# A change to a kernel

A Trainium2 kernel in raw Bass. Each change is traced through the code before it is run; then its result is given, and at the end why.

## The inputs

From the reference program:

~~~python
kernel_name = 'mk_gps_d2_gnn_r32_3f1f0d'
~~~

The reference program's inputs, by name, type and shape:

~~~text
x: float32 [3125, 256]
src: int32 [50000]
dst: int32 [50000]
edge_attr_64: float32 [50000, 64]
edge_weight: float32 [50000]
L0_gnn_weight: float32 [320, 256]
L0_gnn_bias: float32 [256]
L0_mix_w_qkv: float32 [768, 256, 5]
L0_mix_bn_gamma: float32 [768]
L0_mix_bn_beta: float32 [768]
L0_mix_w_dw: float32 [768, 1, 5]
L0_mix_w_pw: float32 [768, 32, 1]
L0_mix_w_res: float32 [256, 512, 1]
L0_mix_b_res: float32 [256]
L0_ffn_router_w: float32 [8, 256]
L0_ffn_w1: float32 [8, 682, 256]
L0_ffn_w2: float32 [8, 256, 682]
L0_ffn_w3: float32 [8, 682, 256]
L1_gnn_W1: float32 [256, 256]
L1_gnn_b1: float32 [256]
L1_gnn_W2: float32 [256, 256]
L1_gnn_b2: float32 [256]
L1_mix_Wq: float32 [256, 256]
L1_mix_bq: float32 [256]
L1_mix_Wk: float32 [256, 256]
L1_mix_bk: float32 [256]
L1_mix_Wv: float32 [256, 256]
L1_mix_bv: float32 [256]
L1_mix_Wo: float32 [256, 256]
L1_mix_bo: float32 [256]
L1_mix_W1: float32 [256, 1024]
L1_mix_b1: float32 [1024]
L1_mix_W2: float32 [1024, 256]
L1_mix_b2: float32 [256]
L1_mix_ln1_g: float32 [256]
L1_mix_ln1_b: float32 [256]
L1_mix_ln2_g: float32 [256]
L1_mix_ln2_b: float32 [256]
L1_ffn_gate_w: float32 [256, 16]
L1_ffn_gate_b: float32 [16]
L1_ffn_w1: float32 [16, 256, 512]
L1_ffn_b1: float32 [16, 512]
L1_ffn_w2: float32 [16, 512, 256]
L1_ffn_b2: float32 [16, 256]
L1_ffn_gamma: float32 [256]
L1_ffn_beta: float32 [256]
~~~

## The kernel

This version passes the check below. Parts that the changes do not touch are left out, as marked.

~~~python
import math
from contextlib import ExitStack
import concourse.bass as bass
from concourse import mybir
F32 = mybir.dt.float32
I32 = mybir.dt.int32
BF16 = mybir.dt.bfloat16
ALU = mybir.AluOpType
ACT = mybir.ActivationFunctionType
AX_X = mybir.AxisListType.X
P = 128
N = 3125
D = 256
DE = 64
E = 50000
NT = -(-N // P)
NTAIL = N - (NT - 1) * P
NPAD = NT * P
GE = 7
EG = -(-E // (GE * P))
ET = EG * GE
# ... lines 22 to 25 left out
RING = 3
# ... lines 27 to 35 left out
CH0 = C0 // P
GRP = 16
GT = 5
NG = NT // GT
GN = GT * P
# ... lines 41 to 46 left out
E0, E1, H1 = 8, 16, 512
# ... lines 48 to 51 left out
    def __init__(self, eng, sem, base=0):
        self.eng, self.sem, self.base, self.n = eng, sem, base, 0
    def did(self, ins):
        ins.then_inc(self.sem, 1)
        self.n += 1
    def settle(self):
        self.eng.wait_ge(self.sem, self.base + self.n)
    def step(self, ins):
        self.did(ins)
        self.settle()
class Memory:
    def __init__(self, nc, ctx, tag):
        self.nc, self.ctx, self.tag, self.sems = nc, ctx, tag, []
    def sb(self, name, shape, dt=F32):
        return self.ctx.enter_context(self.nc.sbuf_tensor(f"{self.tag}_{name}", shape, dt))
    def ps(self, name, shape, dt=F32):
        return self.ctx.enter_context(self.nc.psum_tensor(f"{self.tag}_{name}", shape, dt))
    def sem(self, name):
        if not self.sems:
            self.ctx.callback(self.release)
        self.sems.append(self.nc.alloc_semaphore(f"{self.tag}_{name}"))
        return self.sems[-1]
# ... lines 74 to 76 left out
def row(v):
    return v.rearrange("(a n) -> a n", a=1).to_broadcast([P, v.shape[0]])
# ... lines 79 to 88 left out
class Constants:
    def __init__(self, nc, ctx):
        m = Memory(nc, ctx, "const")
        self.ident = m.sb("ident", [P, P])
        self.before = m.sb("before", [P, P])
        self.ones = m.sb("ones", [P, P])
        self.valid = m.sb("valid", [P, NT])
        self.part = m.sb("part", [P, 1])
        self.zero = m.sb("zero", [P, D + DE + 1])
        built = m.sem("built")
        with nc.Block() as block:
            @block.gpsimd
            def _(pool):
# ... lines 102 to 105 left out
                pool.iota(self.part[:, :], pattern=[[0, 1]], base=0, channel_multiplier=1,
                          allow_small_or_imprecise_dtypes=True).then_inc(built, 1)
                pool.wait_ge(built, 5)
                pool.affine_select(out=self.ident[:, :], in_=self.ident[:, :], compare_op=ALU.not_equal, fill=1.0,
                                   base=0, pattern=[[-1, P]], channel_multiplier=1).then_inc(built, 1)
                pool.affine_select(out=self.before[:, :], in_=self.before[:, :], compare_op=ALU.is_ge, fill=1.0,
                                   base=0, pattern=[[-1, P]], channel_multiplier=1).then_inc(built, 1)
                pool.affine_select(out=self.valid[:, :], in_=self.valid[:, :], compare_op=ALU.is_ge, fill=0.0,
# ... lines 114 to 125 stand in the diff
    for t in range(0, ROWS // P, 9):
        eng.dma_start(flat[:, t:t + 9, :], const.zero[:, 0:width].unsqueeze(1).to_broadcast([P, 9, width])).then_inc(cleared, 16)
def clear_unused(eng, const, rows, cleared):
    for k in range(2):
        eng.dma_start(rows[k * NPAD + N:(k + 1) * NPAD, :], const.zero[0:NPAD - N, 0:D]).then_inc(cleared, 16)
def load_nodes(sp, x, X, cleared, loaded):
# ... lines 132 to 134 left out
    sp.wait_ge(cleared, 1)
# ... lines 136 to 140 left out
        stats = m.sb("stats", [P, NT * 6]) if measured is None else measured
# ... lines 142 to 145 left out
        chain, var_ready, root_ready = m.sem("chain"), m.sem("var_ready"), m.sem("root_ready")
        tile_ready, rows_ready = m.sem("tile_ready"), m.sem("rows_ready")
        row_stored = [m.sem(f"row_stored{k}") for k in range(2)]
        squared = m.sem("squared")
# ... lines 150 to 155 left out
        block = ctx.enter_context(nc.Block())
# ... lines 157 to 211 left out
            def _(pe):
                for e in groups:
                    edge_sums.products(pe, e)
            if add is None:
                @block.gpsimd
                def _(pool):
                    for e in range(groups[0] + 2, min(groups[-1] + 3, EG)):
                        edge_sums.gather(pool, e)
# ... lines 220 to 222 left out
            def _(pool):
                pool.wait_ge(affine_loaded, 32)
                for g in range(NG):
                    for e in beside[g]:
                        if e + 2 < EG:
                            edge_sums.gather(pool, e + 2)
                    x = add[:, g * GT * D:(g + 1) * GT * D].rearrange("p (n d) -> p n d", d=D)
                    pool.tensor_tensor(x, x, beta_row[:, :].unsqueeze(1).to_broadcast([P, GT, D]), ALU.add)\
                        .then_inc(add_ready, 1)
# ... lines 232 to 301 left out
    def __init__(self, nc, ctx, x, X, x_loaded, fills, unused, unused_cleared):
        m = Memory(nc, ctx, "edges")
        self.nodes, self.fills, self.unused = (x, X, x_loaded), fills, (unused, unused_cleared)
        self.src = m.sb("src", [P, ET], I32)
        self.dst = m.sb("dst", [P, ET])
        self.weight = m.sb("weight", [P, ET])
        self.rel = m.sb("rel", [P, ET])
        self.step = m.sb("step", [P, EG])
        self.node = m.sb("node", [P, P])
        self.apart = m.sb("apart", [P, P])
        self.row_at = m.sb("row_at", [1, EG], I32)
        self.strays = m.sb("strays", [1, 1], I32)
# ... lines 314 to 319 left out
        base, fits, pads, row_f = m.sb("base", [P, EG]), m.sb("fits", [P, ET]), m.sb("pads", [P, ET]), m.sb("row_f", [P, EG])
# ... lines 321 to 329 left out
        loaded, made, chain = m.sem("loaded"), m.sem("made"), m.sem("chain")
        floated, based, counted, totalled = m.sem("floated"), m.sem("based"), m.sem("counted"), m.sem("totalled")
        hot, summed, root, rooted = m.sem("hot"), m.sem("summed"), m.sem("root"), m.sem("rooted")
        split, joined, tail_cleared = m.sem("split"), m.sem("joined"), m.sem("tail_cleared")
        stats = m.sb("stats", [P, NT * 6])
        mean, var, dev, rstd, norm_out, sumsq = (m.sb(n, [P, NT]) for n in ("mean", "var", "dev", "rstd", "norm_out", "sumsq"))
        square = m.sb("square", [P, D])
        norm, inv, short, sq, poly, above, below, tmp = (
            m.sb(n, [P, NT]) for n in ("norm", "inv", "short", "sq", "poly", "above", "below", "tmp"))
        var_ready, root_ready, tile_ready, squared = (m.sem(n) for n in ("var_ready", "root_ready", "tile_ready", "squared"))
        norm_ready, stored = m.sem("norm_ready"), m.sem("stored")
        scaled = [m.sem(f"scaled{k}") for k in range(2)]
        floored, norm_rooted, argued, logged = (m.sem(n) for n in ("floored", "norm_rooted", "argued", "logged"))
        by_dve = 3
        block = ctx.enter_context(nc.Block())
        st = stats[:, :].rearrange("p (i s) -> p i s", s=6)
        @block.sync
        def _(sp):
            for to, of in ((self.src, src), (dst_i, dst), (self.weight, weight)):
                sp.dma_start(to[:, :], of).then_inc(loaded, 16)
            x, X, x_loaded = self.nodes
            load_nodes(sp, x, X, tail_cleared, x_loaded)
            for g in range(NG):
                if g < by_dve:
                    sp.wait_ge(scaled[0], (g + 1) * GT)
                else:
                    sp.wait_ge(scaled[1], (g + 1 - by_dve) * GT)
                sp.dma_start(table[g * GT * P:(g + 1) * GT * P, :].rearrange("(n p) d -> p n d", p=P),
                             ready_rows[:, g * GT * D:(g + 1) * GT * D].rearrange("p (n d) -> p n d", d=D)).then_inc(stored, 16)
        @block.gpsimd
        def _(pool):
            pool.iota(self.node[:, :], pattern=[[1, P]], base=0, channel_multiplier=0,
                      allow_small_or_imprecise_dtypes=True).then_inc(made, 1)
            pool.iota(self.apart[:, :], pattern=[[-1, P]], base=0, channel_multiplier=1,
                      allow_small_or_imprecise_dtypes=True).then_inc(made, 1)
            pool.iota(digit[:, :], pattern=[[1, LOW], [0, HB]], base=0, channel_multiplier=0,
                      allow_small_or_imprecise_dtypes=True).then_inc(made, 1)
            pool.affine_select(out=first[:, :], in_=const.ones[:, :], compare_op=ALU.is_ge, fill=0.0,
                               base=0, pattern=[[0, P]], channel_multiplier=-1).then_inc(made, 1)
            pool.wait_ge(stored, NG * 16)
            edge_sums.gather(pool, 0)
# ... lines 371 to 533 left out
def sum_strays(nc, tag, edges, table, sums, cleared, width, weighted, edge_rows=None):
    with ExitStack() as ctx:
        m = Memory(nc, ctx, f"{tag}_all")
        acc = m.sb("acc", [P, NT * width])
        columns = m.sb("columns", [P, NT * P])
        index = m.sb("index", [P, 1], I32)
        message, onehot = m.sb("message", [P, width]), m.sb("onehot", [P, P])
        partial = m.ps("partial", [P, 512])
        ready, indexed, gathered, featured, marked, used, added, taken, asked, stored, fitting, begun = (
            m.sem(n) for n in ("ready", "indexed", "gathered", "featured", "marked", "used", "added", "taken", "asked",
                               "stored", "fitting", "begun"))
        block = ctx.enter_context(nc.Block())
# ... lines 546 to 548 left out
        def _(pool):
            with pool.If(strays(pool) <= 0):
                pool.sem_inc(fitting, 1)
            with pool.Else():
                pool.iota(columns[:, :], pattern=[[1, NT * P]], base=0, channel_multiplier=0,
                          allow_small_or_imprecise_dtypes=True).then_inc(ready, 1)
                pool.wait_ge(ready, 2)
                with pool.Fori(0, ET) as t:
                    pool.wait_ge(indexed, t + 1)
                    pool.sem_inc(asked, 1)
                    pool.indirect_dma_start(out=message[:, 0:D], out_offset=None, in_=table,
                                            in_offset=bass.IndirectOffsetOnAxis(ap=index[:, 0:1], axis=0)).then_inc(gathered, 16)
        @block.scalar
        def _(act):
            with act.If(strays(act) <= 0):
                act.sem_inc(fitting, 1)
            with act.Else():
                with act.Fori(0, ET) as t:
                    act.wait_ge(taken, t + 1)
                    act.copy(index[:, 0:1], edges.src[:, bass.ds(t, 1)]).then_inc(indexed, 1)
# ... lines 569 to 584 left out
        def _(dve):
            with dve.If(strays(dve) <= 0):
                dve.sem_inc(fitting, 1)
            with dve.Else():
# ... lines 589 to 591 left out
                with dve.Fori(0, ET) as t:
                    with dve.Fori(0, NT) as w:
# ... lines 594 to 605 left out
                        dve.tensor_tensor(to, to, partial[:, 0:width], ALU.add).then_inc(added, 1)
        @block.tensor
        def _(pe):
            with pe.If(strays(pe) <= 0):
                pe.sem_inc(fitting, 1)
            with pe.Else():
                pe.wait_ge(ready, 2)
                pe.sem_inc(used, 1)
                pe.sem_inc(taken, 1)
                with pe.Fori(0, ET) as t:
# ... lines 616 to 618 left out
                    pe.sem_inc(begun, 1)
                    with pe.Fori(0, NT) as w:
                        j = t * NT + w
                        pe.wait_ge(marked, j + 1)
                        pe.wait_ge(added, j + 1)
                        pe.matmul(partial[:, 0:width], onehot[:, :], message[:, :], start=True, stop=True).then_inc(used, 1)
# ... lines 625 to 636 stand in the diff
        self.gathered, self.featured = ([m.sem(f"{n}{k}") for k in range(RING)] for n in ("gathered", "featured"))
        self.counting, self.marked, self.shifted, self.used, self.moved, self.stored, self.asked = (
            m.sem(n) for n in ("counting", "marked", "shifted", "used", "moved", "stored", "asked"))
    def slot(self, buf, g, size):
# ... lines 641 to 644 left out
    def held(self, g):
        return self.span[:, (g % 2) * self.width:(g % 2 + 1) * self.width]
    def gather(self, pool, g):
        if g >= RING:
            pool.wait_ge(self.used, g - RING + 1)
        to, w = self.slot(self.message, g, self.width), self.width
        for k in range(GE):
            t = g * GE + k
            pool.sem_inc(self.asked, 1)
# ... lines 654 to 701 left out
        msg, hot, to = self.slot(self.message, g, w), self.slot(self.onehot, g, P), self.partial[:, 0:w]
# ... lines 703 to 720 left out
    def finish(self, sp):
        sp.wait_ge(self.stored, EG * 16)
# ... lines 723 to 728 left out
        weight = m.sb("weight", [P, 2 * C0])
        rows = m.sb("rows", [P, GT * D])
        turned = m.sb("turned", [P, 2 * GN])
        p_turn = m.ps("p_turn", [P, 1024])
        p_out = [m.ps(f"p_out{k}", [P, 1024]) for k in range(2)]
        loaded, scaled, turning, kept, made, stored = (
            m.sem(n) for n in ("loaded", "scaled", "turning", "kept", "made", "stored"))
        block = ctx.enter_context(nc.Block())
        beside = spread(groups, 3 * NG)
        @block.gpsimd
        def _(pool):
            for g in range(groups[0] + 1, groups[-1] + 2):
                edge_sums.gather(pool, g)
        @block.sync
        def _(sp):
            sp.dma_start(weight[:, :], w).then_inc(loaded, 16)
            edge_sums.feed(sp, groups)
# ... lines 746 to 824 left out
        sums, norms = m.sb("sums", [P, 4]), m.sb("norms", [P, 4])
        size, least, inv, a, b = (m.sb(n, [P, 1]) for n in ("size", "least", "inv", "a", "b"))
# ... lines 827 to 832 left out
        loaded, cleared, chain, dwed, act_chain = (m.sem(n) for n in ("loaded", "cleared", "chain", "dwed", "act_chain"))
# ... lines 834 to 840 left out
        block = ctx.enter_context(nc.Block())
# ... lines 842 to 851 left out
        def _(sp):
            for to, of in ((gamma_c, gamma), (beta_c, beta)):
                sp.dma_start(to[:, :], of).then_inc(bn_loaded, 16)
            sp.dma_start(taps[:, :], w_dw).then_inc(loaded, 16)
            sp.wait_ge(cleared, 1)
            for b_ in range(4):
                sp.dma_start(blocks[32 * b_:32 * b_ + 32, :].rearrange("i (q b o) -> i q b o", b=4, o=32)[:, :, b_, :],
                             w_pw[b_, :, :].rearrange("i (q o) -> i q o", o=32)).then_inc(loaded, 16)
            for to, of in ((r_w, w_res), (r_b, row(b_res))):
                sp.dma_start(to[:, :], of).then_inc(res_loaded, 16)
            load_more(sp)
            edge_sums.feed(sp, groups)
            edge_sums.finish(sp)
        @block.gpsimd
        def _(pool):
            for g in range(groups[0] + 1, EG):
                edge_sums.gather(pool, g)
# ... lines 869 to 1053 left out
def load_graph_weights(sp, g_w, g_b, gw, gbias, loaded):
    sp.dma_start(g_w[:, 0:2 * D].rearrange("p (k d) -> p k d", d=D),
# ... lines 1056 to 1062 stand in the diff
        acc = m.sb("acc", [P, NT * AW])
        aggT = [m.sb(f"aggT{k}", [P, 3 * P]) for k in range(3)]
        g_out = [m.sb(f"g_out{k}", [P, D]) for k in range(2)]
        deg, root, norm_in, ntmp = (m.sb(n, [P, NT]) for n in ("deg", "root", "norm_in", "ntmp"))
        sq, norm, inv, tmp = (m.sb(n, [P, NT]) for n in ("sq", "norm", "inv", "tmp"))
        p_turn, p_out = ([m.ps(f"{n}{k}", [P, 512]) for k in range(2)] for n in ("p_turn", "p_out"))
        chain, deg_ready, deg_rooted = (m.sem(n) for n in ("chain", "deg_ready", "deg_rooted"))
        loaded = [m.sem(f"loaded{g}") for g in range(NG)]
        floored, rooted, known, tanhed, inv_ready = (m.sem(n) for n in ("floored", "rooted", "known", "tanhed", "inv_ready"))
        filled = m.sem("filled")
        bent, summed = m.sem("bent"), m.sem("summed")
        turned, kept, made, taken, outed = (m.sem(n) for n in ("turned", "kept", "made", "taken", "outed"))
        block = ctx.enter_context(nc.Block())
        counts = acc[:, :].rearrange("p (i a) -> p i a", a=AW)[:, :, AW - 1]
        @block.sync
        def _(sp):
# ... lines 1079 to 1084 stand in the diff
                pool.wait_ge(bent, (g + 1) * GT)
                x = X[:, g * GT * D:(g + 1) * GT * D]
                pool.tensor_tensor(x, x, FT[:, g * GT * D:(g + 1) * GT * D], ALU.add).then_inc(summed, 1)
        @block.scalar
        def _(act):
            def bend(i):
                act.activation(FT[:, i * D:(i + 1) * D], FT[:, i * D:(i + 1) * D], ACT.Copy, scale=inv[:, i:i + 1]).then_inc(bent, 1)
            act.wait_ge(floored, 1)
            act.activation(norm[:, :], sq[:, :], ACT.Sqrt).then_inc(rooted, 1)
            act.wait_ge(known, 1)
# ... lines 1095 to 1189 left out
    parts = ((0, GT), (GT, 16), (16, NT))
# ... lines 1191 to 1197 left out
        stats = m.sb("stats", [P, NT * 6])
# ... lines 1199 to 1201 left out
        kw_loaded, kb_loaded, more_loaded, taken, stored = (
            m.sem(n) for n in ("kw_loaded", "kb_loaded", "more_loaded", "taken", "stored"))
        loaded = [m.sem(f"loaded{k}") for k in range(3)]
        chain, var_ready, root_ready, shift_ready, normed = (
            m.sem(n) for n in ("chain", "var_ready", "root_ready", "shift_ready", "normed"))
        turned, kept, kv_made, cut, exped, k_ready, summed = (
            m.sem(n) for n in ("turned", "kept", "kv_made", "cut", "exped", "k_ready", "summed"))
        block = ctx.enter_context(nc.Block())
# ... lines 1210 to 1236 left out
        def _(pool):
            pool.wait_ge(stored, NG * 16)
            for e in range(0, groups[-1] + 2):
                edge_sums.gather(pool, e)
# ... lines 1241 to 1409 left out
        chain, q_made, cut, exped, q_ready, summed, o_ready, turned, kept, made, taken, headed = (
            m.sem(n) for n in ("chain", "q_made", "cut", "exped", "q_ready", "summed", "o_ready", "turned",
                               "kept", "made", "taken", "headed"))
        block = ctx.enter_context(nc.Block())
# ... lines 1414 to 1416 left out
        def _(sp):
            edge_sums.feed(sp, groups)
        @block.gpsimd
        def _(pool):
            for e in range(groups[0] + 1, groups[-1] + 2):
                edge_sums.gather(pool, e)
# ... lines 1423 to 1557 left out
        stats = [measured, m.sb("stats", [P, NT * 6])]
# ... lines 1559 to 1563 left out
        loaded, chain, turned, kept, h_made, h_ready, made, taken = (
            m.sem(n) for n in ("loaded", "chain", "turned", "kept", "h_made", "h_ready", "made", "taken"))
# ... lines 1566 to 1568 left out
        block = ctx.enter_context(nc.Block())
# ... lines 1570 to 1573 left out
        def _(sp):
            for k, (g_, n_) in enumerate((norm_in, norm_out)):
                sp.dma_start(gamma[k][:, :], row(g_)).then_inc(rows_loaded, 16)
                sp.dma_start(beta[k][:, :], row(n_)).then_inc(rows_loaded, 16)
            sp.dma_start(b1_[:, :], b1).then_inc(loaded, 16)
            sp.dma_start(b2_[:, :], row(b2)).then_inc(loaded, 16)
            edge_sums.feed(sp, groups)
            edge_sums.finish(sp)
        @block.gpsimd
        def _(pool):
            for e in range(groups[0] + 1, EG):
                edge_sums.gather(pool, e)
# ... lines 1586 to 1755 left out
def neighbour_rows(nc, const, sums, table, XNT, X, gw, g_bias, stats):
    spans = ((0, 5), (5, 10), (10, 15), (15, 20), (20, 23), (23, 25))
    with ExitStack() as ctx:
        m = Memory(nc, ctx, "side")
        gb, gb2 = m.sb("gb", [P, D]), m.sb("gb2", [P, D])
        acc, xn = m.sb("acc", [P, NT * D]), m.sb("xn", [P, NT * D])
        uT = [m.sb(f"uT{k}", [P, D]) for k in range(3)]
        square, sumsq = m.sb("square", [P, D]), m.sb("sumsq", [P, NT])
        inv, tmp, sq = m.sb("inv", [P, NT]), m.sb("tmp", [P, NT]), m.sb("sq", [P, NT])
# ... lines 1765 to 1773 stand in the diff
            return buf[:, g * GT * D:(g + 1) * GT * D].rearrange("p (i d) -> p i d", d=D)
        @block.sync
        def _(sp):
            for g in range(NG):
                sp.dma_start(rows_of(acc, g), sums[g * GT * P:(g + 1) * GT * P, :].rearrange("(i p) d -> p i d", p=P))\
                    .then_inc(loaded[g], 16)
            for to, k in ((gb, 0), (gb2, 1)):
                sp.dma_start(to[:, :], row(g_bias[k, :])).then_inc(gb_loaded, 16)
        @block.scalar
        def _(act):
# ... lines 1784 to 1786 left out
            def keep(i):
                act.wait_ge(turned, i + 1)
# ... lines 1789 to 1791 left out
            def square_up(i):
                if i:
                    act.wait_ge(squared, i)
                act.activation(square[:, :], acc[:, i * D:(i + 1) * D], ACT.Square, accum_out=sumsq[:, i:i + 1]).then_inc(squared, 1)
            def root(s):
# ... lines 1797 to 1807 stand in the diff
                    square_up(i)
                root(s)
            kept_to = 0
            for s, (a, b) in enumerate(spans):
# ... lines 1812 to 1830 stand in the diff
            ts, tt, stt = dve.tensor_scalar, dve.tensor_tensor, dve.scalar_tensor_tensor
            def stage(g):
                dve.wait_ge(loaded[g], 32)
                u, a = (t[:, g * GT * D:(g + 1) * GT * D] for t in (xn, acc))
                stt(out=u, in0=u, scalar=1.0, in1=a, op0=ALU.add, op1=ALU.mult).then_inc(staged, 1)
            def bend(s):
# ... lines 1837 to 1839 left out
                dve.wait_ge(staged, min(s, NG - 1) + 1)
                tt(nb.rearrange("p (i d) -> p i d", d=D), p_o[s % 2][:, 0:(b - a) * D].rearrange("p (i d) -> p i d", d=D),
                   gb[:, :].unsqueeze(1).to_broadcast([P, b - a, D]), ALU.add).then_inc(taken, 1)
                dve.wait_ge(taken, s + 1)
                stt(out=nb, in0=nb, scalar=0.2, in1=nb, op0=ALU.mult, op1=ALU.max).then_inc(bent, 1)
            def scales(s):
                a, b = spans[s]
                dve.wait_ge(squared, b)
                c.step(ts(sq[:, a:b], sumsq[:, a:b], 1e-24, None, ALU.max))
                dve.sem_inc(floored, 1)
# ... lines 1850 to 1865 stand in the diff
            dve.wait_ge(gb_loaded, 32)
            c.step(tt(gb[:, :], gb[:, :], gb2[:, :], ALU.add))
            for s in range(len(spans)):
                bend(s)
                if s + 2 < NG:
# ... lines 1871 to 1880 stand in the diff
            def turn(i):
                pe.wait_ge(staged, i // GT + 1)
# ... lines 1883 to 1887 left out
                mm.then_inc(turned, 1)
            turn(0)
            turn(1)
            for s, (a, b) in enumerate(spans):
                if s > 1:
                    pe.wait_ge(taken, s - 1)
                for i in range(a, b):
                    to = p_o[s % 2][:, (i - a) * D:(i - a + 1) * D]
# ... lines 1896 to 1899 left out
                    for h in range(2):
                        mm = pe.matmul(to, uT[i % 3][:, h * P:(h + 1) * P],
                                       gw[:, (2 + h) * D:(3 + h) * D], start=False, stop=(h == 1))
                    mm.then_inc(made, 1)
# ... lines 1904 to 1925 stand in the diff
        first, second = self.first, self.second
        c.step(tt(second[:, :], second[:, :], first[:, :], ALU.subtract))
        if not biased:
            c.step(tt(three(self.logit), three(self.logit), first[:, :].unsqueeze(2).to_broadcast([P, NT, self.ne]), ALU.subtract))
        dve.sem_inc(asked, 1)
# ... lines 1931 to 1935 left out
        else:
# ... lines 1937 to 1943 left out
            c.step(tt(self.gate[0][:, :], total[:, :], first[:, :], ALU.mult))
    def exponentials(self, act, asked, exped, biased):
        act.wait_ge(asked, 1)
# ... lines 1947 to 1953 stand in the diff
        down_too = ne == E0
        weight, bias_row, loaded, logit, first, second = (
            self.weight, self.bias_row, self.loaded, self.logit, self.first, self.second)
        XN = m.sb("XN", [P, NT * D])
        stats = m.sb("stats", [P, NT * 6]) if measured is None else measured
        mean, rstd = self.mean, self.rstd
        var, tmp = m.sb("var", [P, NT]), m.sb("tmp", [P, NT])
        turned = [m.sb(f"turned{k}", [P, 4 * P]) for k in range(2)]
        logitT = [m.sb(f"logitT{k}", [ne, 2 * P]) for k in range(2)]
        taken_to = 0
        def in_rows(size, dt=F32):
# ... lines 1965 to 1967 left out
            part = XN[:, first_one:taken_to]
# ... lines 1969 to 1972 left out
        number, base, size, until = (m.sb(n, [P, ne]) for n in ("number", "base", "size", "until"))
        size_i = m.sb("size_i", [P, ne], I32)
        slot, slot_i, part_i = m.sb("slot", [P, 2 * NT]), m.sb("slot_i", [P, 2 * NT], I32), m.sb("part_i", [P, 2 * NT], I32)
        lane, tile, code = (m.sb(n, [P, 2 * NT], BF16) for n in ("lane", "tile", "code"))
        if down_too:
            lanes, places = in_rows(P * HT, BF16), in_rows(tj * HT, BF16)
        else:
            lanes, places = m.sb("lanes", [P, P * HT], BF16), m.sb("places", [P, tj * HT], BF16)
# ... lines 1981 to 1993 stand in the diff
        counted, ranked, numbered, named, marked, listed = (
            m.sem(n) for n in ("counted", "ranked", "numbered", "named", "marked", "listed"))
        block = ctx.enter_context(nc.Block())
        three = lambda b: b[:, :].rearrange("p (i e) -> p i e", e=ne)
        over = lambda b: b[:, :].unsqueeze(2).to_broadcast([P, NT, ne])
        by_tile = lambda b: b.rearrange("p (s t) -> p s t", t=HT)
# ... lines 2000 to 2003 left out
        st = stats[:, :].rearrange("p (i s) -> p i s", s=6)
        def width(j):
            return min(2, NT - 2 * j)
# ... lines 2007 to 2021 stand in the diff
            for g in range(NG):
# ... lines 2023 to 2032 stand in the diff
            c = Chain(dve, chain)
# ... lines 2034 to 2047 left out
            c.step(dve.reciprocal(rstd[:, :], tmp[:, :]))
            refine(c, rstd, var, tmp)
# ... lines 2050 to 2058 stand in the diff
                c.step(tt(three(logit), p_back[:, 0:W].rearrange("p (i e) -> p i e", e=ne),
                          bias_row[:, :].unsqueeze(1).to_broadcast([P, NT, ne]), ALU.add))
            for k, (of, top) in enumerate(((logit, first), (work, second))):
# ... lines 2062 to 2072 left out
            dve.sem_inc(counted, 1)
# ... lines 2074 to 2091 left out
            dve.sem_inc(numbered, 1)
# ... lines 2093 to 2097 left out
            c.step(tt(ends_of, ends_of, big[:, :].unsqueeze(1).to_broadcast([P, 2, 1]), ALU.add))
            c.step(dve.tensor_copy(slot_i[:, :], slot[:, :]))
            c.step(ts(part_i[:, :], slot_i[:, :], P - 1, None, ALU.bitwise_and))
# ... lines 2101 to 2107 stand in the diff
                    dve.wait_ge(listed, u - 1)
                if u:
# ... lines 2110 to 2113 left out
                tt(by_tile(on_tile[u % 2][:, tj * HT:]), by_tile(here[:, :]), of(code, tj), ALU.mult).then_inc(marked, 1)
# ... lines 2115 to 2128 left out
        def _(act):
            def keep(j):
                w = width(j)
                act.wait_ge(turning, j + 1)
# ... lines 2133 to 2136 left out
            def keep_logits(j):
                w = width(j)
                act.wait_ge(made, j + 1)
# ... lines 2140 to 2145 stand in the diff
            for j in range(NP):
                if j + 1 < NP:
# ... lines 2148 to 2150 left out
        def _(pe):
            def turn(j):
                pe.wait_ge(tile_ready, 2 * j + width(j))
# ... lines 2154 to 2158 left out
                mm.then_inc(turning, 1)
# ... lines 2160 to 2194 left out
HC = 6
HM = (HC - 1) * P
HR = H0 - HM
HB0 = 64
HJ = HB0 + HR
U0 = 2 * (2 * HM + HJ)
# ... lines 2201 to 2209 left out
        x_turned, x_kept, up_copied, h_made, silued, h_ready, made = (
            m.sem(n) for n in ("x_turned", "x_kept", "up_copied", "h_made", "silued", "h_ready", "made"))
        kept = [m.sem(f"kept{k}") for k in range(2)]
        x_loaded = [m.sem(f"x_loaded{k}") for k in range(2)]
        stored = [m.sem(f"stored{k}") for k in range(2)]
        asked, chain, asked_exp, exped = (m.sem(n) for n in ("asked", "chain", "asked_exp", "exped"))
        block = ctx.enter_context(nc.Block())
        steps = routing.tiles // 2
        pieces = ((0, 2 * HM), (2 * HM, U0))
# ... lines 2219 to 2296 left out
        def _(act):
            with act.Fori(0, steps) as r:
                for k in range(2):
                    act.wait_ge(h_made, (r * 2 + k + 1) * 2)
                    act.wait_ge(h_ready, r * 2 + k)
                    act.activation(gate_h[:, 0:HM], p_h[k][:, 0:HM], ACT.Silu).then_inc(silued, 1)
                    act.activation(gate_h[0:HR, HM:HM + P], p_h[k][0:HR, 2 * HM:2 * HM + P], ACT.Silu).then_inc(silued, 1)
            routing.exponentials(act, asked_exp, exped, biased=False)
# ... lines 2305 to 2350 left out
        loaded, x_turned, x_kept, up_copied, h_made, h_ready, made, kept = (
            m.sem(n) for n in ("loaded", "x_turned", "x_kept", "up_copied", "h_made", "h_ready", "made", "kept"))
        x_loaded = [m.sem(f"x_loaded{k}") for k in range(2)]
        stored = [m.sem(f"stored{k}") for k in range(2)]
# ... lines 2355 to 2360 left out
        def _(sp):
            sp.dma_start(up_b[:, :], b1).then_inc(loaded, 16)
            sp.dma_start(down_b[:, :], row(b2)).then_inc(loaded, 16)
# ... lines 2364 to 2475 left out
        def _(sp):
            if base is not None:
                for g in range(NG):
                    sp.dma_start(to[:, g * GT * D:(g + 1) * GT * D].rearrange("p (i d) -> p i d", d=D),
                                 base[g * GT * P:(g + 1) * GT * P, :].rearrange("(i p) d -> p i d", p=P)).then_inc(based, 16)
            sp.wait_ge(cleared, 64)
            for g in range(NG):
                load(sp, g, 0)
        @block.scalar
        def _(act):
            act.wait_ge(cleared, 64)
            for g in range(NG):
                load(act, g, 1)
# ... lines 2489 to 2550 left out
        def _(pool):
            pool.wait_ge(beta_loaded, 16)
            for g in range(NG):
                pool.tensor_tensor(group(XB, g), group(X, g), beta_row[:, :].unsqueeze(1).to_broadcast([P, GT, D]),
                                   ALU.add).then_inc(added, 1)
# ... lines 2556 to 2624 left out
            def scale(n):
                a, b = parts[n]
                root_, rstd_, var_ = root[:, a:b], rstd[:, a:b], var[:, a:b]
                dve.wait_ge(root_ready, n + 1)
                c.step(dve.reciprocal(rstd_, root_))
                refine(c, rstd_, var_, root_)
                for i in range(a, b):
                    if i % GT == 0:
                        dve.wait_ge(added, i // GT + 1)
                    stt(out=tile(Z, i), in0=tile(Z, i), scalar=rstd[:, i:i + 1], in1=tile(XB, i),
                        op0=ALU.mult, op1=ALU.add).then_inc(finished, 1)
# ... lines 2636 to 2647 left out
def build(nc, a, out):
    def scratch(name, rows):
        return nc.dram_tensor(name, [rows, D], F32).ap()
    with ExitStack() as ctx:
        const = Constants(nc, ctx)
        m = Memory(nc, ctx, "main")
        X = m.sb("X", [P, NT * D])
# ... lines 2655 to 2660 stand in the diff
        cleared = [m.sem(f"cleared{k}") for k in range(2)]
        table0, table1 = scratch("table0", NPAD), scratch("table1", NPAD)
# ... lines 2663 to 2695 stand in the diff
            w1, w2 = p.sb("w1", [P, 2 * FF]), p.sb("w2", [P, FF // P * D])
            qw, ow, ob, qb = p.sb("qw", [P, 2 * D]), p.sb("ow", [P, 2 * D]), p.sb("ob", [P, D]), p.sb("qb", [P, 2])
            XNT, kv, heads = p.sb("XNT", [P, 2 * NPAD]), p.sb("kv", [P, 2 * (P + 1)]), p.sb("heads", [P, 2 * HW])
            more = [(qw[:, :], a["m1_q"]), (qb[:, :], a["m1_q_b"]), (ow[:, :], a["m1_o"]), (ob[:, :], row(a["m1_o_b"])),
                    (w1[:, :], a["m1_w1"]), (w2[:, :], a["m1_w2"]), (gw[:, :], a["g1_w"])]
            with ExitStack() as inner:
# ... lines 2702 to 2706 left out
                feed_forward(nc, const, XN, X, w1, w2, a["m1_b1"], a["m1_b2"], (a["m1_g1"], a["m1_n1"]),
                             (a["m1_g2"], a["m1_n2"]), row_stats, edge_sums, beside[2])
            sum_strays(nc, "agg1", edges, table1, sums1, cleared[1], D, True)
# ... lines 2710 to 2727 stand in the diff
    k, n = w.shape
# ... lines 2729 to 2783 left out
~~~

## The check

Each version is built for the chip and then run in the instruction-level simulator with its race detector on. The run must end, and the outputs must be finite and agree with the reference within bounds. A version can fail by a data race, a semaphore race, a deadlock, NaN or inf, wrong values, a read of memory that it has not written, or a refusal by the build. The simulator fills memory that was never written with NaN and refuses most reads of bytes that still belong to an earlier tile.

## Change 1, to the kernel above

~~~diff
--- before.py
+++ after.py
@@ -114,12 +114,6 @@
                                    base=N - 1, pattern=[[-P, NT]], channel_multiplier=-1).then_inc(built, 1)
                 pool.memset(self.zero[:, :], 0.0).then_inc(built, 1)
                 pool.wait_ge(built, 9)
-def start_loads(nc, pieces, loaded):
-    with nc.Block() as block:
-        @block.scalar
-        def _(act):
-            for to, of in pieces:
-                act.dma_start(to, of).then_inc(loaded, 16)
 def clear_sums(eng, const, sums, cleared):
     flat = sums.rearrange("(t p) d -> p t d", p=P)
     width = sums.shape[1]
@@ -625,12 +619,12 @@
                     pe.wait_ge(used, (t + 1) * NT + 1)
                     pe.sem_inc(taken, 1)
 class EdgeSums:
-    def __init__(self, nc, ctx, tag, edges, table, sums, cleared, width, weighted, edge_rows=None):
+    def __init__(self, nc, ctx, tag, edges, table, sums, cleared, width, weighted, edge_rows=None, onehot=None):
         m = Memory(nc, ctx, tag)
         self.edges, self.table, self.sums, self.cleared = edges, table, sums, cleared
         self.width, self.weighted, self.edge_rows = width, weighted, edge_rows
         self.message = m.sb("message", [P, RING * GE * width])
-        self.onehot = m.sb("onehot", [P, RING * GE * P])
+        self.onehot = m.sb("onehot", [P, RING * GE * P]) if onehot is None else onehot
         self.shift = m.sb("shift", [P, RING * P])
         self.span = m.sb("span", [P, 2 * width])
         self.partial = m.ps("partial", [P, 512])
@@ -1056,7 +1050,7 @@
                  gw[0:2 * P, :].rearrange("(k p) d -> p k d", p=P)).then_inc(loaded, 16)
     sp.dma_start(g_w[0:DE, 2 * D:3 * D], gw[2 * P:, :]).then_inc(loaded, 16)
     sp.dma_start(g_b[:, :], row(gbias)).then_inc(loaded, 16)
-def graph_rows(nc, const, sums, X, FT, sumsq, g_w, g_b, w_loaded, stats):
+def graph_rows(nc, const, sums, X, FT, sumsq, g_w, g_b, w_loaded, stats, behind):
     AW = D + DE + 1
     with ExitStack() as ctx:
         m = Memory(nc, ctx, "graph")
@@ -1079,6 +1073,10 @@
             for g in range(NG):
                 sp.dma_start(acc[:, g * GT * AW:(g + 1) * GT * AW].rearrange("p (i a) -> p i a", a=AW),
                              sums[g * GT * P:(g + 1) * GT * P, :].rearrange("(i p) a -> p i a", p=P)).then_inc(loaded[g], 16)
+            parts, landed = behind
+            sp.wait_ge(loaded[1], 16)
+            for to, of in parts:
+                sp.dma_start(to, of).then_inc(landed, 16)
         @block.gpsimd
         def _(pool):
             for g in range(NG):
@@ -1765,9 +1763,8 @@
         p_t = [m.ps(f"p_t{k}", [P, 512]) for k in range(2)]
         p_o = [m.ps(f"p_o{k}", [P, 3 * 512]) for k in range(2)]
         loaded = [m.sem(f"loaded{g}") for g in range(NG)]
-        chain, staged, turned, kept, made, taken, bent, squared, floored, rooted, known, scaled, added = (
-            m.sem(n) for n in ("chain", "staged", "turned", "kept", "made", "taken", "bent", "squared", "floored", "rooted",
-                               "known", "scaled", "added"))
+        chain, staged, turned, kept, made, taken, bent, squared, floored, rooted = (
+            m.sem(n) for n in ("chain", "staged", "turned", "kept", "made", "taken", "bent", "squared", "floored", "rooted"))
         gb_loaded = m.sem("gb_loaded")
         block = ctx.enter_context(nc.Block())
         def rows_of(buf, g):
@@ -1797,11 +1794,6 @@
                 a, b = spans[s]
                 act.wait_ge(floored, s + 1)
                 act.activation(tmp[:, a:b], sq[:, a:b], ACT.Sqrt).then_inc(rooted, 1)
-            def scale(s):
-                act.wait_ge(known, s + 1)
-                for i in range(*spans[s]):
-                    y = acc[:, i * D:(i + 1) * D]
-                    act.activation(y, y, ACT.Copy, scale=inv[:, i:i + 1]).then_inc(scaled, 1)
             def after(s):
                 act.wait_ge(bent, s + 1)
                 for i in range(*spans[s]):
@@ -1812,19 +1804,9 @@
                 while kept_to < min(b + 2, NT):
                     keep(kept_to)
                     kept_to += 1
-                if s > 1:
-                    scale(s - 2)
                 if s:
                     after(s - 1)
-            scale(len(spans) - 2)
             after(len(spans) - 1)
-            scale(len(spans) - 1)
-        @block.gpsimd
-        def _(pool):
-            for s, (a, b) in enumerate(spans[:-2]):
-                pool.wait_ge(scaled, b)
-                x = X[:, a * D:b * D]
-                pool.tensor_tensor(x, x, acc[:, a * D:b * D], ALU.add).then_inc(added, 1)
         @block.vector
         def _(dve):
             c = Chain(dve, chain)
@@ -1850,16 +1832,12 @@
                 dve.wait_ge(rooted, s + 1)
                 c.step(dve.reciprocal(inv[:, a:b], tmp[:, a:b]))
                 refine_columns(c, inv, sq, tmp, a, b)
-                dve.sem_inc(known, 1)
             def finish(s):
-                a, b = spans[s]
-                if s < len(spans) - 2:
-                    dve.wait_ge(added, s + 1)
-                else:
-                    dve.wait_ge(scaled, b)
-                    x = X[:, a * D:b * D]
-                    c.step(tt(x, x, acc[:, a * D:b * D], ALU.add))
-                for i in range(a, b):
+                for i in range(*spans[s]):
+                    x = X[:, i * D:(i + 1) * D]
+                    c.did(stt(out=x, in0=acc[:, i * D:(i + 1) * D], scalar=inv[:, i:i + 1], in1=x, op0=ALU.mult, op1=ALU.add))
+                c.settle()
+                for i in range(*spans[s]):
                     dve.bn_stats(stats[:, i * 6:(i + 1) * 6], X[:, i * D:(i + 1) * D])
             stage(0)
             stage(1)
@@ -1871,10 +1849,8 @@
                     stage(s + 2)
                 if s:
                     scales(s - 1)
-                if s > 1:
-                    finish(s - 2)
+                    finish(s - 1)
             scales(len(spans) - 1)
-            finish(len(spans) - 2)
             finish(len(spans) - 1)
         @block.tensor
         def _(pe):
@@ -1904,22 +1880,20 @@
                     if i + 2 < NT:
                         turn(i + 2)
 class Routing:
-    def __init__(self, nc, ctx, tag, ne):
+    def __init__(self, nc, ctx, tag, ne, gate):
         m = Memory(nc, ctx, tag)
         self.ne, self.tag = ne, tag
         self.tiles = -(-((2 * N + ne * (P - 1)) // P) // 2) * 2
-        self.gate = [m.sb(f"gate{k}", [P, NT]) for k in range(2)]
+        self.gate = gate
         self.mean, self.rstd = m.sb("mean", [P, NT]), m.sb("rstd", [P, NT])
         self.logit, self.first, self.second = m.sb("logit", [P, NT * ne]), m.sb("first", [P, NT]), m.sb("second", [P, NT])
         self.token_at, self.row_at = (m.sb(n, [P, self.tiles], I32) for n in ("token_at", "row_at"))
         self.expert = m.sb("expert", [1, self.tiles + 2], I32)
         self.weight, self.bias_row = m.sb("weight", [P, 2 * ne]), m.sb("bias_row", [P, ne])
         self.loaded = m.sem("loaded")
-    def start_weights(self, nc, w, bias):
-        start_loads(nc, [(self.weight[:, :], w)] + ([] if bias is None else [(self.bias_row[:, :], row(bias))]), self.loaded)
-    def route(self, nc, const, X, bias, table, measured=None, behind=((), None)):
+    def route(self, nc, const, X, w, bias, table, measured=None, behind=()):
         with ExitStack() as ctx:
-            self.build(nc, Memory(nc, ctx, f"{self.tag}r"), ctx, const, X, bias, table, measured, behind)
+            self.build(nc, Memory(nc, ctx, f"{self.tag}r"), ctx, const, X, w, bias, table, measured, behind)
     def gates(self, dve, c, asked, exped, biased):
         ts, tt, stt = dve.tensor_scalar, dve.tensor_tensor, dve.scalar_tensor_tensor
         three = lambda b: b[:, :].rearrange("p (i e) -> p i e", e=self.ne)
@@ -1947,7 +1921,7 @@
         if not biased:
             act.activation(self.logit[:, :], self.logit[:, :], ACT.Exp)
         act.activation(self.second[:, :], self.second[:, :], ACT.Exp).then_inc(exped, 1)
-    def build(self, nc, m, ctx, const, X, bias, table, measured, behind):
+    def build(self, nc, m, ctx, const, X, w_in, bias, table, measured, behind):
         ne, tj = self.ne, self.tiles
         W, HT = NT * ne, (NT + 1) // 2
         NP = HT
@@ -1981,13 +1955,12 @@
         on_lane = [in_rows(P * HT, BF16) for _ in range(2)]
         on_tile = [in_rows(2 * tj * HT, BF16) for _ in range(2)]
         here = in_rows(tj * HT, BF16)
-        part_1 = m.sb("part_1", [P, 1])
+        part_1, upto = m.sb("part_1", [P, 1]), m.sb("upto", [P, P], BF16)
         found, at_slot, filled, second_half = m.sb("found", [P, 2 * tj]), *(m.sb(n, [P, tj]) for n in ("at_slot", "filled", "second_half"))
         p_t = [m.ps(f"p_t{k}", [P, 512]) for k in range(3)]
         p_lt = [m.ps(f"p_lt{k}", [P, 512]) for k in range(2)]
         p_back, p_before, p_total = (m.ps(n, [P, 512]) for n in ("p_back", "p_before", "p_total"))
         p_slot, p_list = p_t[0][:, 0:2 * tj], p_t[1][0:1, 0:tj + 2]
-        numbered_c = m.sem("numbered_c")
         made_c, chain, var_ready, root_ready, tile_ready, stored = (
             m.sem(n) for n in ("made_c", "chain", "var_ready", "root_ready", "tile_ready", "stored"))
         turning, kept, made, logits_kept, back = (m.sem(n) for n in ("turning", "kept", "made", "logits_kept", "back"))
@@ -2007,15 +1980,10 @@
         @block.gpsimd
         def _(pool):
             for to, pattern, start, step in (
-                    (number[:, :], [[1, ne]], -64, 0), (code[:, :], [[1, 2 * NT]], 0, 0), (part_1[:, :], [[0, 1]], 1, 1)):
+                    (number[:, :], [[1, ne]], -64, 0), (code[:, :], [[1, 2 * NT]], 0, 0), (part_1[:, :], [[0, 1]], 1, 1),
+                    (upto[:, :], [[1, P]], 0, 0)):
                 pool.iota(to, pattern=pattern, base=start, channel_multiplier=step,
                           allow_small_or_imprecise_dtypes=True).then_inc(made_c, 1)
-            if down_too:
-                pool.wait_ge(stored, NG * 16)
-                pool.wait_ge(back, NP)
-            for to, size in ((lanes, P), (places, tj)):
-                pool.iota(to[:, :], pattern=[[1, size], [0, HT]], base=0, channel_multiplier=0,
-                          allow_small_or_imprecise_dtypes=True).then_inc(numbered_c, 1)
             pool.wait_ge(stored, NG * 16)
         @block.sync
         def _(sp):
@@ -2023,10 +1991,8 @@
                 sp.wait_ge(tile_ready, (g + 1) * GT)
                 sp.dma_start(table[g * GT * P:(g + 1) * GT * P, :].rearrange("(n p) d -> p n d", p=P),
                              XN[:, g * GT * D:(g + 1) * GT * D].rearrange("p (n d) -> p n d", d=D)).then_inc(stored, 16)
-            parts, landed = behind
-            if parts:
-                sp.wait_ge(stored, NG * 16)
-            for to, of in parts:
+            sp.wait_ge(stored, NG * 16)
+            for to, of, landed in behind:
                 sp.dma_start(to, of).then_inc(landed, 16)
         @block.vector
         def _(dve):
@@ -2050,9 +2016,16 @@
             for i in range(NT):
                 ts(XN[:, i * D:(i + 1) * D], X[:, i * D:(i + 1) * D], mean[:, i:i + 1], rstd[:, i:i + 1],
                    ALU.subtract, ALU.mult).then_inc(tile_ready, 1)
+            dve.wait_ge(made_c, 4)
+            if down_too:
+                dve.wait_ge(turning, NP)
+                dve.wait_ge(stored, NG * 16)
+            for to, n in ((lanes, P), (places, tj)):
+                c.did(dve.tensor_copy(by_tile(to[:, :]), upto[:, 0:n].unsqueeze(2).to_broadcast([P, n, HT])))
             dve.wait_ge(back, NP)
-            dve.wait_ge(made_c, 3)
             dve.wait_ge(stored, NG * 16)
+            if bias is not None:
+                dve.wait_ge(loaded, 32)
             if bias is None:
                 c.step(dve.tensor_copy(logit[:, :], p_back[:, 0:W]))
             else:
@@ -2101,7 +2074,6 @@
             c.did(dve.tensor_copy(lane[:, :], part_i[:, :]))
             c.step(ts(slot_i[:, :], slot_i[:, :], 7, None, ALU.arith_shift_right))
             c.step(dve.tensor_copy(tile[:, :], slot_i[:, :]))
-            dve.wait_ge(numbered_c, 2)
             for u, (k, a, _) in enumerate(units):
                 of = lambda b, w: b[:, k * NT + a:k * NT + a + HT].unsqueeze(1).to_broadcast([P, w, HT])
                 if u > 1:
@@ -2140,6 +2112,9 @@
                 if j > 1:
                     act.wait_ge(back, j - 1)
                 act.copy(logitT[j % 2][:, 0:w * P], p_lt[j % 2][0:ne, 0:w * P]).then_inc(logits_kept, 1)
+            act.dma_start(weight[:, :], w_in).then_inc(loaded, 16)
+            if bias is not None:
+                act.dma_start(bias_row[:, :], row(bias)).then_inc(loaded, 16)
             act.wait_ge(var_ready, 1)
             act.activation(tmp[:, :], var[:, :], ACT.Sqrt).then_inc(root_ready, 1)
             keep(0)
@@ -2655,6 +2630,7 @@
         x_loaded = m.sem("x_loaded")
         sumsq = m.sb("sumsq", [P, NT])
         row_stats = m.sb("row_stats", [P, NT * 6])
+        gates = [m.sb(f"gates{k}", [P, NT]) for k in range(2)]
         graph = ctx.enter_context(ExitStack())
         sums0 = nc.dram_tensor("sums0", [ROWS, D + DE + 1], F32).ap()
         sums1 = nc.dram_tensor("sums1", [ROWS, D], F32).ap()
@@ -2663,33 +2639,36 @@
         moe_in, moe_out = ([scratch(f"moe_{n}{k}", r) for k in range(2)] for n, r in (("in", NPAD), ("out", 2 * NPAD)))
         unused_cleared = m.sem("unused_cleared")
         edges = Edges(nc, graph, a["x"], X, x_loaded, ((sums0, cleared[0]), (sums1, cleared[1])), moe_out, unused_cleared)
+        held = ctx.enter_context(ExitStack())
+        p = Memory(nc, held, "moe0")
+        up, up_loaded = p.sb("up", [P, E0 * U0]), p.sem("up_loaded")
+        up_parts = [(up[:, e * U0:(e + 1) * U0], a["f0_w13"][:, e * U0:(e + 1) * U0]) for e in range(E0)]
         with ExitStack() as part:
             p = Memory(nc, part, "layer0")
             XN = p.sb("XN", [P, NT * D])
-            YT, stats = p.sb("YT", [P, CH0 * NPAD]), p.sb("stats", [P, CH0 * NG * 12])
+            YT, onehot = up[:, 0:CH0 * NPAD], up[:, CH0 * NPAD:CH0 * NPAD + RING * GE * P]
+            stats = p.sb("stats", [P, CH0 * NG * 12])
             g_w, g_b, g_loaded = p.sb("g_w", [P, 3 * D]), p.sb("g_b", [P, D]), p.sem("g_loaded")
             with ExitStack() as inner:
                 scale = Memory(nc, inner, "mapping").sb("scale", [P, NT])
-                edge_sums = EdgeSums(nc, inner, "agg0", edges, table0, sums0, cleared[0], D + DE + 1, False, a["edge_rows"])
+                edge_sums = EdgeSums(nc, inner, "agg0", edges, table0, sums0, cleared[0], D + DE + 1, False, a["edge_rows"],
+                                     onehot)
                 edges.prepare(nc, const, a["src"], a["dst"], a["edge_weight"], XN, YT, table0, scale, edge_sums)
                 qkv_channels(nc, const, XN, scale, a["m0_qkv"], YT, stats, edge_sums, range(0, QKV_GROUPS))
                 mixer(nc, const, YT, stats, a["m0_gamma"], a["m0_beta"], XN, sumsq, a["m0_dw"], a["m0_pw"], a["m0_res"],
                       a["m0_res_b"], edge_sums, range(QKV_GROUPS, EG),
                       lambda sp: load_graph_weights(sp, g_w, g_b, a["g0_w"], a["g0_b"], g_loaded))
             sum_strays(nc, "agg0", edges, table0, sums0, cleared[0], D + DE + 1, False, a["edge_rows"])
-            graph_rows(nc, const, sums0, X, XN, sumsq, g_w, g_b, g_loaded, row_stats)
+            graph_rows(nc, const, sums0, X, XN, sumsq, g_w, g_b, g_loaded, row_stats, (up_parts, up_loaded))
         with ExitStack() as part:
-            routing = Routing(nc, part, "route0", E0)
-            routing.start_weights(nc, a["f0_router"], None)
-            with ExitStack() as held:
-                p = Memory(nc, held, "moe0")
-                up, up_loaded = p.sb("up", [P, E0 * U0]), p.sem("up_loaded")
-                start_loads(nc, [(up[:, e * U0:(e + 1) * U0], a["f0_w13"][:, e * U0:(e + 1) * U0])
-                                 for e in range(E0)], up_loaded)
-                down, down_loaded = p.sb("down", [P, E0 * HC * D]), p.sem("down_loaded")
-                down_parts = [(down[:, e * HC * D:(e + 1) * HC * D], a["f0_w2"][:, e * HC * D:(e + 1) * HC * D]) for e in range(E0)]
-                routing.route(nc, const, X, None, moe_in[0], row_stats, behind=(down_parts, down_loaded))
-                gated_experts(nc, const, routing, moe_in[0], moe_out[0], up, up_loaded, down, down_loaded)
+            routing = Routing(nc, held, "route0", E0, gates)
+            p = Memory(nc, part, "moe0b")
+            down, down_loaded = p.sb("down", [P, E0 * HC * D]), p.sem("down_loaded")
+            down_parts = [(down[:, e * HC * D:(e + 1) * HC * D], a["f0_w2"][:, e * HC * D:(e + 1) * HC * D]) for e in range(E0)]
+            routing.route(nc, const, X, a["f0_router"], None, moe_in[0], row_stats, behind=[(to, of, down_loaded) for to, of in down_parts])
+            gated_experts(nc, const, routing, moe_in[0], moe_out[0], up, up_loaded, down, down_loaded)
+        held.close()
+        with ExitStack() as part:
             p = Memory(nc, part, "layer1")
             XN = p.sb("XN", [P, NT * D])
             gw, kw = p.sb("gw", [P, 4 * D]), p.sb("kw", [P, 4 * D])
@@ -2710,18 +2689,17 @@
             neighbour_rows(nc, const, sums1, table1, XNT, X, gw, a["g1_b"], row_stats)
         graph.close()
         with ExitStack() as part:
-            routing = Routing(nc, part, "route1", E1)
-            routing.start_weights(nc, a["f1_router"], a["f1_router_b"])
+            routing = Routing(nc, part, "route1", E1, gates)
             with ExitStack() as held:
                 p = Memory(nc, held, "moe1")
                 up, up_loaded = p.sb("up", [P, E1 * 2 * H1]), p.sem("up_loaded")
-                start_loads(nc, [(up[:, e * 2 * H1:(e + 4) * 2 * H1], a["f1_w1"][:, e * 2 * H1:(e + 4) * 2 * H1])
-                                 for e in range(0, E1, 4)], up_loaded)
+                up_parts = [(up[:, e * 2 * H1:(e + 4) * 2 * H1], a["f1_w1"][:, e * 2 * H1:(e + 4) * 2 * H1])
+                            for e in range(0, E1, 4)]
                 down, down_loaded = p.sb("down", [P, E1 * 2 * H1]), p.sem("down_loaded")
                 down_parts = [(down[:, e * 2 * H1:(e + 4) * 2 * H1], a["f1_w2"][:, e * 2 * H1:(e + 4) * 2 * H1])
                               for e in range(0, E1, 4)]
-                routing.route(nc, const, X, a["f1_router_b"], moe_in[1], row_stats,
-                              behind=(down_parts, down_loaded))
+                routing.route(nc, const, X, a["f1_router"], a["f1_router_b"], moe_in[1], row_stats,
+                              [(to, of, up_loaded) for to, of in up_parts] + [(to, of, down_loaded) for to, of in down_parts])
                 relu_experts(nc, const, routing, moe_in[1], moe_out[1], up, up_loaded, a["f1_b1"], down, down_loaded, a["f1_b2"])
             finish(nc, const, routing, moe_out[1], X, a["f1_gamma"], a["f1_beta"], out, unused_cleared)
 def chunks(w):
~~~

### Trace

1. The hunks in order:
   - `start_loads` is removed.
   - `EdgeSums` may take a given `onehot`.
   - `graph_rows` gains `behind`: SP DMAs into `up` after `loaded[1]`.
   - `neighbour_rows` loses ACT `scale`, the Pool add and the semaphores `known`, `scaled`, `added`. DVE `finish` now does multiply-add from `acc`, `inv` and `X`.
   - `Routing` takes `gate` from outside and loses `start_weights`. ACT loads `weight` and `bias_row` inside the block.
   - `lanes`/`places` are filled by DVE from a new bf16 `upto` instead of Pool iota; `numbered_c` goes and `made_c` rises to 4.
   - `behind` becomes triples.
   - `build` adds `gates` and the `held` stack. `up` is allocated before layer 0, with `YT` and `onehot` as slices of it. Routing 0 is freed before layer 1.

2. Do the slices fit inside `up`? `NPAD = 3200` and `RING * GE * P = 3*7*128 = 2688`. `YT` takes `CH0*3200` columns and `onehot` the next 2688, so the two are disjoint. `up` has `8*U0`, with `U0 = 2*(2*640 + 64 + H0 - 640)`. The lines with `C0` and `H0` are left out. With six chunks and H0 near 682, the need is 21888 against 22176. An overflow cannot be read from the print.

3. Who may still touch `YT` or `onehot` when `up_parts` start? `YT` goes to `prepare`, `qkv_channels` and `mixer`; `onehot` goes to the `EdgeSums` of `inner`. `graph_rows` runs after all these blocks and after `sum_strays`, and is given `XN`, not `YT`. The mixer's SP also calls `edge_sums.finish`, which waits `stored` to `EG*16 = 896`, so products that read `onehot` are behind it. No old reader is left, and `acc` in `graph_rows` is separate memory.

4. The new SP lines: `sp.wait_ge(loaded[1], 16)`. SP itself issued `loaded[0..4]`, one DMA each, so 16 is the full count of one DMA and nothing else increments it. Eight DMAs then bring `up_loaded` to 128, as the eight of `start_loads` did. They may stay in flight past the block. `up` lives in `held`, which is closed only after `gated_experts`, the consumer that is handed `up_loaded`. Routing 0 and `down` get other bytes. This ordering is closed, given the consumer's unchanged wait.

5. Lifetimes on the stacks: `graph` opens, then `held` (`up`), then layer 0's `part` closes. Next routing 0 enters `held` while the new `part` is still empty, then `down` enters `part`. `part` closes first, freeing `down`; `held.close()` frees routing, then `up`. That is last-in first-out. `graph.close()` comes later. Layer 1 runs without routing 0's token lists; the gates live in main. The call that combines expert rows there is left out, so whether it reads any other routing buffer is not visible; the printed design keeps `gates` alive for it.

6. Space during route 0, in bytes per partition: `up` 88704 (with the guessed H0), `down` 8*6*256*4 = 49152, `X` and `XN` 51200, constants about 2.9K, edges about 7.7K, `turned` plus `logitT` 6144, and small buffers about 5K. That comes to roughly 211K against the 212992 that follows from the Trainium skill's SBUF page (about 208 KiB usable). The same set was live before; the new item is `upto`, 128*2 = 256 bytes, while the gates merely moved. Left-out allocations prevent an exact total. The margin is thin and the growth is 256 bytes, so this stays a small risk.

7. Space in layer 0: `graph_rows` has `up` 88704, `X`, `XN` 51200, `acc` 25*321*4 = 32100, `aggT` 4608, `g_out` 2048 and `g_w`, `g_b` 4096, plus constants and edges, near 195K. This fits. During aggregation `onehot` moves rather than grows, with 1152 bytes of slack added.

8. Routing fills: Pool writes `number`, `code`, `part_1`, `upto`, making `made_c` 4, and DVE waits 4, so `upto` is written first. `upto` holds 0..127, exact in bf16. For `down_too`, `lanes` and `places` lie in `XN`. DVE waits `turning >= NP = 13`, after which the PE transposes that read `XN` have completed, and `stored >= 80`, five full DMAs. Does PE's count reach 13? There is one increment per `j` and `NP = HT = 13`. The waited work needs `tile_ready`, already issued, and ACT `keep`, which does not depend on DVE's later steps, so there is no cycle there. `keep_logits` has `act.wait_ge(back, j - 1)` from PE; no DVE step enters.

9. `c.did` of the two copies has no settle at once. The next `c.step` waits for `base + n`, all counts, long before `by_tile(here)` work reads `lanes` or `places`. `places` has `n = tj`: 58 for E0 and 66 for E1, both within 128 columns of `upto`. The destination view `[P, n, HT]` agrees with the broadcast shape. Removing `numbered_c` leaves no reader of it in the print.

10. Router weights: ACT issues both DMAs first, with nothing before them to wait on. `loaded` reaches 16 without bias and 32 with it. DVE now waits 32 before `bias_row`. PE's wait is in left-out lines. The old DVE code shows no wait for `bias_row` here, so the ordering had to come from an unseen wait, which still meets the same totals 16 and 32. For route 1, `up` is loaded behind `stored`: four DMAs of 16 on `up_loaded`, 64 as before, and four on `down_loaded`; different semaphores keep the counts apart.

11. `neighbour_rows`, first trip: `s = 1`, `bend(1)`, `stage(3)`, `scales(0)`: `wait_ge(squared, 5)`, floor, `rooted` 1, reciprocal and refine into `inv[:, 0:5]`, then `finish(0)`. `squared >= 5` says ACT has read `acc` columns of tiles 0..4; `bend(0)`, before it on DVE and awaited by ACT through `bent`, wrote them. Could ACT still write `acc`? Only the removed `scale` did so in the print. Is `inv` complete? Formerly `dve.sem_inc(known, 1)` followed `refine_columns`, and a sequencer increment is no completion signal, so the refinement had to settle itself.

12. `finish`: five `stt` counted by `c.did`, one `c.settle()`, then `bn_stats` reads `X`; the same-engine hazard named in the Trainium skill's VectorE page is thus waited on. Tiles are disjoint. Last trip: `scales(5)`, `finish(5)` over tiles 23, 24, with `squared` 25. Every tile 0..24 gets added once.

13. Could the loss of the ACT and Pool waits make a cycle? ACT `after(0)` needs `bent` 1, then `floored` 1. DVE gives that after `bend(1)`, which needs PE products whose `keep(0..11)` ACT issued earlier. `finish` waits only on its own chain. No cycle forms.

14. Weighing: no fault follows from the printed lines. The riskiest new access is the `up` DMA over `YT` and `onehot`; the block order and `sp.wait_ge(self.stored, EG * 16)` close it. What remains is thin SBUF room and left-out users of the freed routing buffers. The forecast is a pass.

Verdict before the run: it passes the check (chance of passing: 82 in 100).

### Result

The version passed the check.

## Why change 1 passed

A near version failed with a data race:

~~~text
RaceCondition: Single-core race (core 0)
WRITE(route1r_XN) without proper synchronization with prior op READ(route1r_XN) that updates route1r_stored to 16, but this WRITE only waited on route1r_stored >= 0 since its last clear or decrement (233 increments before that are not counted). The prior op is SDMA packets on HWDGE queue of SP (qSPDynamicHW) engines 0,1,2,3,4,5,6,7,8,9,10,11,12,13,14,15 (#247 on engine 0).
[cut]
~~~

From that version to this one:

~~~diff
--- before.py
+++ after.py
@@ -2024,4 +2024,5 @@
                 c.did(dve.tensor_copy(by_tile(to[:, :]), upto[:, 0:n].unsqueeze(2).to_broadcast([P, n, HT])))
             dve.wait_ge(back, NP)
+            dve.wait_ge(stored, NG * 16)
             if bias is not None:
                 dve.wait_ge(loaded, 32)
~~~

The place most easily broken is the reuse of `XN` as routing scratch. `on_lane`, `on_tile` and `here` are cut from it by `in_rows`, while SP still stores `XN` to `table` with five DMAs, each incrementing `stored` by 16.

Under `if down_too`, the new fill code has its own `dve.wait_ge(stored, NG * 16)`, because `lanes` and `places` lie in `XN` there. That is route 0 (`ne == E0`). In route 1 those two are separate `m.sb` buffers and the branch is skipped. The only printed DVE wait for the stores is then the unconditional one after `dve.wait_ge(back, NP)`. It looks redundant beside the new guarded one, but is not.

The near version lacked exactly that line. Its message names a write to `route1r_XN` against the SP queue's read, with `route1r_stored` waited only to `>= 0`. The writer is likely DVE filling scratch; the message does not name it. `back` shows that PE consumed its operands, not that the DMAs have finished reading `XN`.

The deciding rule comes from the message and the code: a DVE write over an SP DMA's source needs a wait that shows that DMA complete. The Trainium skill's DMA page agrees that only the full increment shows completion. The kernel before the change held the same wait, after `dve.wait_ge(made_c, 3)`. A chip run is not run.

The trace in hindsight. The forecast was right. One step holds a false count: step 9 gives `tj` as 58 and 66, but the inner `// P` rounds down, so `self.tiles` is 56 for E0 and 64 for E1; both still fit the 128 columns of `upto`, so its conclusion stands. Step 8 came nearest to the fault of the near version: it counted `stored >= 80` as five full DMAs, but only inside the `down_too` branch, so it covers route 0. No step asked which wait guards `XN` in route 1, and step 14 named the `up` DMA over `YT` and `onehot` as riskiest instead.

Steps 2 and 6 used guessed `C0` and `H0`. Steps 5, 10 and 11 leaned on left-out users, an unseen PE wait and the unseen body of `refine_columns`. The pass settles, for the build and simulator, that space sufficed and that no freed routing buffer was misread.

To carry over. When scratch shares bytes with a buffer still being stored by DMA, and a new wait for the stores sits under a condition, trace each instance of the class through the other branch and find the wait that orders its first scratch write.
